# A change to a kernel

A Trainium2 kernel in raw Bass. Each change is traced through the code before it is run; then its result is given, and at the end why.

## The inputs

From the reference program:

~~~python
kernel_name = 'mk_gps_d1_gnn_r8_0a5db4'
~~~

The reference program's inputs, by name, type and shape:

~~~text
x: float32 [1250, 1024]
src: int32 [40000]
dst: int32 [40000]
L0_gnn_W_self0: float32 [1024, 1024]
L0_gnn_W_neigh0: float32 [1024, 1024]
L0_gnn_b0: float32 [1024]
L0_gnn_W_self1: float32 [1024, 1024]
L0_gnn_W_neigh1: float32 [1024, 1024]
L0_gnn_b1: float32 [1024]
L0_mix_Wq: float32 [1024, 1024]
L0_mix_Wk: float32 [1024, 1024]
L0_mix_Wv: float32 [1024, 1024]
L0_mix_proj: float32 [1024, 256]
L0_ffn_Wq: float32 [4, 1024, 1024]
L0_ffn_bq: float32 [4, 1024]
L0_ffn_Wk: float32 [4, 1024, 1024]
L0_ffn_bk: float32 [4, 1024]
L0_ffn_Wv: float32 [4, 1024, 1024]
L0_ffn_bv: float32 [4, 1024]
L0_ffn_Wg1: float32 [1024, 128]
L0_ffn_bg1: float32 [128]
L0_ffn_Wg2: float32 [128, 4]
L0_ffn_bg2: float32 [4]
L0_ffn_Wo: float32 [1024, 1024]
L0_ffn_bo: float32 [1024]
~~~

## The kernel

This version passes the check below. Parts that the changes do not touch are left out, as marked.

~~~python
import concourse.bass as bass
from concourse import mybir
from contextlib import ExitStack
class Count:
    def __init__(self):
        self.n, self.turn, self.per = 0, None, 0
    def add(self):
        self.n += 1
        return self.n if self.turn is None else self.turn * self.per + self.n
    def enter(self, turn, per):
        self.turn, self.per, self.start = turn, per, self.n
    def leave(self, turns):
        assert self.n - self.start == self.per, (self.n - self.start, self.per)
        self.turn, self.n = None, self.start + self.per * turns
def gps_layer_kernel(nc, x, src, dst, W_self0, W_neigh0, b0, W_self1, W_neigh1, b1,
                     mWq, mWk, mWv, proj, fWq, fbq, fWk, fbk, fWv, fbv, Wg1, bg1, Wg2, bg2,
                     Wo, bo, out, adj, base, y0hi, y0lo, s0T, x2d, qhi, qlo, khi, klo, vhi, vlo,
                     degrow):
    f32, f32r = mybir.dt.float32, mybir.dt.float32r
    bf16, f16, i32 = mybir.dt.bfloat16, mybir.dt.float16, mybir.dt.int32
    u32 = mybir.dt.uint32
    ALU, ACT, AX = mybir.AluOpType, mybir.ActivationFunctionType, mybir.AxisListType
    ds = bass.ds
    R, D = x.shape
    T = 125
    NT = R // T
    KB = D // 128
    E = src.shape[0]
    ET = E // T
    GE = 4
    NG = ET // GE
    RING = 4 * GE
    PF_ = proj.shape[1]
    PB = PF_ // 128
    DW = 32
    NW = -(-R // DW)
    AW = NW * DW
    KW = NT * DW
    NE = fWq.shape[0]
    H, HD = 16, 64
    WQ = 256
    NQ = D // WQ
    CH = [(0, 418), (418, 416), (834, 416)]
    CM = CH[0][1]
    HB = 4
    UN = 3 * NT
    LAG = 3
    SCORES_AT = [3 * t for t in range(NT)]
    ROWS_AT = [min(q + 3, UN - 1) for q in SCORES_AT]
    OUT_AT = [(4, 5, 7, 8, 10, 11), (4, 6, 7, 9, 10, 12), (5, 6, 8, 9, 10, 12)]
    OUT_STEPS = [(NT * (k + 1) - 1 + d, k, part) for k in range(3 * HB) for part, d in enumerate(OUT_AT[k % 3])]
    def output_steps(n, first, last):
        steps = [(k, part) for at_, k, part in OUT_STEPS if at_ == n or (last and n == HB * UN and at_ > n)]
        return steps + [(k - 3 * HB, part) for at_, k, part in OUT_STEPS if at_ - HB * UN == n and not first
                        and n < HB * UN]
    MG = [(0, 4), (4, 8), (8, NT)]
    SCH = [(0, 512), (512, 512), (1024, R - 1024)]
    SCALE = 0.125
    FAST_MAX = 4096.0
    assert R == NT * T and E == ET * T and ET == NG * GE and NW % 2 == 0
    ctx = ExitStack()
    with ctx:
        def sb(name, shape, dt=f32):
            return ctx.enter_context(nc.sbuf_tensor(name, shape, dt))
        def sem(name):
            return ctx.enter_context(nc.semaphore(name))
# ... lines 67 to 88 left out
        ARENA = 208160
# ... lines 90 to 93 left out
        def at(name, shape, dt, offset):
            return nc.alloc_sbuf_tensor_at(name, shape, dt, offset=base_at + offset)
        XTh = at("XTh", [128, KB, R], f32r, 0)
        XTl = at("XTl", [128, KB, R], f32r, 40000)
# ... lines 98 to 129 left out
        L = G0 + 32768
# ... lines 131 to 174 left out
        KH = [at(f"KH{i}", [128, R], f32r, place[i][0]) for i in range(HB)]
        QS = [at(f"QS{i}", [128, R], f32r, place[i][1]) for i in range(HB)]
        KM = [at(f"KM{i}", [HD + 2, R], f32r, place[i][2]) for i in range(HB)]
        QM = [at(f"QM{i}", [HD + 2, R], f32r, place[i][3]) for i in range(HB)]
        VS = [at(f"VS{i}", [T, NT, 2 * HD], f32r, V0 + 5120 * i) for i in range(2)]
        VL = [at(f"VL{i}", [T, NT, HD], f32r, V0 + 10240 + 2560 * i) for i in range(2)]
        EX = [at(f"EX{i}", [T, CM], f32, V0 + 15360 + 1696 * i) for i in range(3)]
        EH = [at(f"EH{i}", [T, CM], f32r, V0 + 20448 + 1696 * i) for i in range(4)]
        EL = [at(f"EL{i}", [T, CM], f32r, V0 + 27232 + 1696 * i) for i in range(4)]
        RB = at("RB", [HD, CM], f32, V0 + 34016)
        OB = [at(f"OB{i}", [128, CM], f32, V0 + 35712 + 1696 * i) for i in range(2)]
        MB = at("MB", [T, 2, HD + 2], f32r, V0 + 39104)
# ... lines 187 to 189 left out
        ps = ctx.enter_context(nc.psum_tensor("ps", [128, 8 * 512], f32))
        def bank(i, p=128, n=512, c=0):
            return ps[0:p, 512 * i + c:512 * i + c + n]
# ... lines 193 to 196 left out
        N, HI, STORED = {}, {}, {}
# ... lines 198 to 207 left out
        ST_END = st
        ORDER = ["Mq", "Mk", "KV", "Y0", "S0", "Y1", "S1", "Q", "K", "V", "O"]
        SIZE = dict(zip(names, tiles))
        def slot_free(ph, u, i):
            k = ORDER.index(ph)
            before = 0 if k == 0 else N[ORDER[k - 1]] + SIZE[ORDER[k - 1]] * (3 + u) // 4
            same = N[ph] + SIZE[ph] * (1 + u) // 4
            if isinstance(i, int):
                return (before, same)[i]
            return i * (same - before) + before
        WIN_Y0 = list(range(2, 2 * NT, 3))
        NS0 = NW // 2 - len(WIN_Y0)
        WIN_S0 = [list(range(j * NS0 // 12, (j + 1) * NS0 // 12)) for j in range(12)]
        assert len(WIN_Y0) % 2 == 0 and NS0 % 2 == 0
        WRDY = {k: 4 * i for i, k in enumerate(["Mq", "Mk", "Y0", "S0", "Y1", "S1", "Q", "K", "V", "O"])}
        s_const = sem("s_const")
# ... lines 224 to 235 left out
        s_acc = sem("s_acc")
# ... lines 237 to 248 left out
        s_degp = sem("s_degp")
        s_deg = sem("s_deg")
        s_slow = sem("s_slow")
        s_dinv = sem("s_dinv")
# ... lines 253 to 306 left out
        s_ao = sem("s_ao")
        s_aol = sem("s_aol")
        s_x2r = [sem(f"s_x2r{k}") for k in range(4)]
        s_bo = sem("s_bo")
        block = ctx.enter_context(nc.Block())
        xt = x.rearrange("(t p) c -> t p c", p=T)
        def wait_apart(eng, sem_, value):
            eng.wait_ge(sem_, value)
            if not isinstance(value, int):
                eng.sem_inc(s_passed, 1)
        def load_qk(eng, h):
            k, rows = h % HB, slice(h * HD, (h + 1) * HD)
            for d_, a_ in ((KH[k][0:HD], khi), (KH[k][HD:128], khi), (QS[k][0:HD], qhi), (QS[k][HD:128], qlo),
                           (KM[k][0:HD], klo), (QM[k][0:HD], qhi)):
                eng.dma_start(d_.bitcast(f32), a_[rows, :]).then_inc(s_qk[k] if h else s_qk_first, 16)
        @block.sync
        def _(sp):
# ... lines 324 to 328 left out
            for t in range(2 * NT):
                if t >= 2:
                    sp.wait_ge(s_xn if t < NT + 2 else s_xg, t - 1 if t < NT + 2 else t - 1 - NT)
                sp.dma_start(xs[:, t % 2, :], xt[t % NT, :, :]).then_inc(s_x[t % 2], 16)
                if t == 1:
                    sp.dma_start(raw[:, 0, :], src.rearrange("(p e) -> p e", p=NG)).then_inc(s_edges, 16)
                    sp.dma_start(raw[:, 1, :], dst.rearrange("(p e) -> p e", p=NG)).then_inc(s_edges, 16)
            sp.wait_ge(s_acc, N["KV"])
            sp.dma_start(b1B[:, :], b1.partition_broadcast(T)).then_inc(s_b1, 16)
            for t in range(NT + 1):
                if t < NT:
                    if t >= 2:
                        sp.wait_ge(s_done, 4 + N["NUM"] + 2 * (t - 1))
                    sp.dma_start(xr[:, t % 2, :], xt[t, :, :]).then_inc(s_xr[t % 2], 16)
                if t >= 1:
                    for c in range(2):
                        sp.wait_ge(s_done, 4 + N["NUM"] + 2 * (t - 1) + c + 1)
                        sp.dma_start(base[(t - 1) * T:t * T, 512 * c:512 * c + 512], bt2[:, c, :])\
                          .then_inc(s_bt[c], 16)
            def store_cols(ph, outs, tb):
                with sp.Fori(0, 2) as i:
                    for j in range(12):
                        u, b, c = j // 6, j // 3 % 2, j % 3
                        c0, cn = CH[c]
                        slot = (N[ph] + j) % 4
                        sp.wait_ge(s_done, i * 12 + (4 + N[ph] + j + 1))
                        for o_, t_ in zip(outs, tb):
                            dst_ = o_[ds(i * 512 + (2 * u + b) * 128, 128), c0:c0 + cn]
                            sp.dma_start(dst_, t_[:, slot, 0:cn]).then_inc(s_st[slot], 16)
            def store_rows(ph, outs, tb):
                with sp.Fori(0, 2) as i:
                    for j in range(2 * NT):
                        u, t = j // NT, j % NT
                        slot = (N[ph] + j) % 4
                        sp.wait_ge(s_done, i * (2 * NT) + (4 + N[ph] + j + 1))
                        for o_, t_ in zip(outs, tb):
                            sp.dma_start(o_[t * T:(t + 1) * T, ds(i * 512 + u * WQ, WQ)], t_[0:T, slot, 0:WQ])\
                              .then_inc(s_st[slot], 16)
            def stored(ph_next):
                for k in range(4):
                    sp.wait_ge(s_st[k], STORED[ph_next])
            store_rows("Y0", [y0hi, y0lo], y0t)
            store_cols("S0", [s0T], [s0t])
            stored("HT")
            y0v = [a.rearrange("(s p) c -> p s c", p=T) for a in (y0hi, y0lo)]
            for blk in range(KB):
                if blk >= 2:
                    sp.wait_ge(s_acc, N["HT"] + 3 * (blk - 1))
                for a_, d_ in zip(y0v, (y0sh, y0sl)):
                    sp.dma_start(d_[blk % 2][:, :, :].bitcast(f32), a_[:, :, blk * 128:(blk + 1) * 128])\
                      .then_inc(s_y0[blk % 2], 16)
                for c, (c0, cn) in enumerate(CH):
                    m = 3 * blk + c
                    if m >= 2:
                        sp.wait_ge(s_zt, m - 1)
                    elif m == 0:
                        sp.wait_ge(s_deg, len(CH))
                    sp.dma_start(s0c[:, m % 2, 0:cn], s0T[blk * 128:(blk + 1) * 128, c0:c0 + cn])\
                      .then_inc(s_s0[m % 2], 16)
                    if c != 1 and 2 <= blk < 2 + NT // 2:
                        b = 2 * (blk - 2) + c // 2
                        sp.dma_start(adj.rearrange("(b p) d -> p b d", p=T)[:, b:b + 1, :],
                                     adjr[:, b:b + 1, :].bitcast(f32)).then_inc(s_adj, 16)
                    if m == 5:
                        sp.wait_ge(s_dinv, 3)
                        sp.dma_start(degrow.rearrange("(a n) -> a n", a=1), deginvB[0:1, :]).then_inc(s_row, 16)
                        sp.wait_ge(s_row, 16)
                        with nc.allow_non_contiguous_dma(reason="one small column layout"):
                            sp.dma_start(deginv[:, :], degrow.rearrange("(t p) -> p t", p=T)).then_inc(s_row, 16)
            store_rows("S1", [base], [bs])
            stored("X2")
            sp.wait_ge(s_acc, N["X2"])
            sp.wait_ge(s_adj, 16 * NT)
            adv = adj.rearrange("(b p) d -> p b d", p=T)
            for t in range(NT + 1):
                if t < NT:
                    if t >= 2:
                        sp.wait_ge(s_acc, N["X2"] + 2 * (t - 1))
                    sp.dma_start(adt[t % 2][:, :, :].bitcast(f32), adv[:, :, t * T:t * T + 128])\
                      .then_inc(s_at[t % 2], 16)
                    if t >= 2:
                        sp.wait_ge(s_done, 4 + N["X2"] + 2 * (t - 1))
                    sp.dma_start(b2[:, t % 2, :], base[t * T:(t + 1) * T, :]).then_inc(s_b2[t % 2], 16)
                if t >= 1:
                    sp.wait_ge(s_done, 4 + N["X2"] + 2 * t)
                    sp.dma_start(x2d[(t - 1) * T:t * T, :], x2s[:, (t - 1) % 2, :]).then_inc(s_x2[(t - 1) % 2], 16)
                if t == 0:
                    sp.dma_start(wg1[:, :, :], Wg1.rearrange("(k p) n -> p k n", p=128)).then_inc(s_gw, 16)
                    sp.dma_start(wg2[:, :], Wg2).then_inc(s_gw, 16)
                    sp.dma_start(bgr[:, 0:NE], bg2.rearrange("(a n) -> a n", a=1)).then_inc(s_gw, 16)
                    with nc.allow_non_contiguous_dma(reason="one small column layout"):
                        sp.dma_start(bg1c[:, :], bg1.rearrange("(p a) -> p a", a=1)).then_inc(s_gw, 16)
            sp.wait_ge(s_acc, N["Q"])
            for k_, b_ in enumerate((fbq, fbk, fbv)):
                sp.dma_start(b3[:, k_, :], b_).then_inc(s_eb, 16)
            store_cols("Q", [qhi, qlo], ot2)
            store_cols("K", [khi, klo], ot2)
            store_rows("V", [vhi, vlo], ot2)
            stored("V")
            def load_v(h):
                k, cols = h % 2, slice(h * HD, (h + 1) * HD)
                for d_, a_ in ((VS[k][:, :, 0:HD], vhi), (VL[k][:, :, :], vlo)):
                    sp.dma_start(d_.bitcast(f32), a_.rearrange("(s p) c -> p s c", p=T)[:, :, cols])\
                      .then_inc(s_v[k], 16)
            sp.wait_ge(s_acc, N["O"])
# ... lines 434 to 452 left out
        def _(g):
# ... lines 454 to 458 left out
            g.affine_select(out=ident[:, :], in_=ident[:, :], compare_op=ALU.not_equal, fill=1.0,
                            base=0, pattern=[[-1, 128]], channel_multiplier=1).then_inc(s_const, 1)
            imp = dict(allow_small_or_imprecise_dtypes=True)
            g.iota(iot[:, :], pattern=[[1, KW]], base=0, channel_multiplier=0, **imp).then_inc(s_const, 1)
            g.iota(tk[:, :], pattern=[[KW, NW]], base=0, channel_multiplier=0, **imp).then_inc(s_const, 1)
# ... lines 464 to 468 left out
            def split_half(w, u, kh, hi_value):
                g.tensor_copy(Wh[u][:, 4 * kh:4 * kh + 4, :], w).then_inc(s_gp, 1)
                g.wait_ge(s_gp, hi_value)
                g.tensor_sub(Wl[u][:, 4 * kh:4 * kh + 4, :], w, Wh[u][:, 4 * kh:4 * kh + 4, :].bitcast(f32))\
                 .then_inc(s_wready, 1)
            def cols_(i, u):
                c0 = i * 512 + u * WQ
                return slice(c0, c0 + WQ) if isinstance(i, int) else ds(c0, WQ)
# ... lines 477 to 490 left out
            def mix_load(q, kh):
                wv = (mWq, mWk)[q // 4].rearrange("(k p) n -> p k n", p=128)
                g.dma_start(Wst[:, kh, :, :], wv[:, 4 * kh:4 * kh + 4, cols_(q % 4 // 2, q % 2)]).then_inc(s_w[kh], 16)
# ... lines 494 to 523 left out
            def expert_load(q, kh):
                wv = (fWq, fWk, fWv)[q // 4].rearrange("e (k p) n -> p e k n", p=128)
                for a, e in enumerate((e1, e2)):
                    g.dma_start(wst2[:, kh, a, :, :], wv[:, ds(e, 1), 4 * kh:4 * kh + 4, q % 4 * WQ:(q % 4 + 1) * WQ]
                                .rearrange("p e k n -> p (e k) n")).then_inc(s_we[kh], 16)
# ... lines 529 to 555 left out
            def odd_lows(i, hh):
                for q in range(UN):
                    n = hh * UN + q
                    if q % 2:
                        cn = CH[q // NT][1]
                        wait_apart(g, s_ex, i * (HB * UN) + (n + 1 + 2))
                        g.tensor_sub(EL[n % 4][:, 0:cn], EX[n % 3][:, 0:cn], EH[n % 4][:, 0:cn].bitcast(f32))\
                         .then_inc(s_el[1], 1)
# ... lines 564 to 571 left out
        def _(act):
            act.sem_inc(s_winev, 2)
            act.sem_inc(s_ex, 2)
            def highs(ph, loops, per, dst_of, bias_of=None, p=128, cols=None, uses=0, after=None):
                with act.Fori(0, loops) as i:
                    for j in range(per):
# ... lines 578 to 587 left out
            def window_out(w, u):
                wait_apart(act, s_win, w + 1)
                act.copy(adjr[:, :, ds(w * DW, DW)].bitcast(f32),
                         bank(4 + u, T, KW).rearrange("p (b d) -> p b d", d=DW)).then_inc(s_winev, 1)
            def transposed_hi(t, m):
                for b in range(2):
                    act.wait_ge(s_T, m(b))
                    act.copy(XTh[:, 4 * b:4 * b + 4, t], bank(4 + b, 128, 4 * T).rearrange("p (k n) -> p k n", n=T))\
                       .then_inc(s_Thi, 1)
            def feature_exp(m, p, n_):
                act.wait_ge(s_elm, m + 1)
                act.activation(elm[0:p, m % 2, 0:n_], elm[0:p, m % 2, 0:n_], ACT.Exp).then_inc(s_ele, 1)
            def weights_hi(q):
                for kh in range(2):
                    act.wait_ge(s_w[kh], 16 * (q + 1))
                    if kh == 0 and q >= 2:
                        act.wait_ge(s_acc, 2 * (q - 1))
                    act.copy(Wh[q % 2][:, 4 * kh:4 * kh + 4, :], Wst[:, kh, :, :]).then_inc(s_whi, 1)
# ... lines 606 to 649 left out
            def y0_windows(i, j):
                if j in WIN_Y0:
                    k = WIN_Y0.index(j)
                    window_out(act.snap(i * len(WIN_Y0) + k), k % 2)
# ... lines 654 to 666 left out
            for m in range(3 * KB):
                c0, cn = CH[m % 3]
                act.wait_ge(s_zt, m + 1)
                act.copy(XTh[:, m // 3, c0:c0 + cn], zt[:, m % 2, 0:cn]).then_inc(s_hh, 1)
            act.wait_ge(s_adj, 16 * NT)
            highs("Y1", 2, 2 * NT, lambda i, j: y1h[:, j % NT, ds(i * 512 + j // NT * WQ, WQ)], p=T, cols=lambda j: WQ)
# ... lines 673 to 702 left out
            def maxima_rows(i, h1, grp):
                t0, t1 = MG[grp]
                act.wait_ge(s_mt, i * (HB * NT) + (h1 * NT + t1))
                act.copy(QM[h1 % HB][HD:HD + 2, t0 * T:t1 * T], ps[HD:HD + 2, 3584:3584 + (t1 - t0) * T])\
                   .then_inc(s_mr, 1)
            def output_hi(i, k):
                h, (c0, cn) = k // 3, CH[k % 3]
                rows = slice(HD * (h % 2), HD * (h % 2) + HD)
                blk = i * (HB // 2) + h // 2
                act.wait_ge(s_ob, i * (3 * HB) + (k + 1 + 2))
                act.activation(XTh[rows, ds(blk, 1), c0:c0 + cn].rearrange("p a n -> p (a n)"), OB[k % 2][rows, 0:cn],
                               ACT.Identity, bias=qkvb[rows, ds(blk + 2 * KB, 1)]).then_inc(s_ao, 1)
            def heads(i, first, last):
                for n in range(HB * UN):
                    h, q = n // UN, n % UN
                    c, j = q // NT, q % NT
                    cn = CH[c][1]
                    for grp in range(3):
                        if q == min(ROWS_AT[MG[grp][1] - 1] + 1, UN - 1) and not (last and h == HB - 1):
                            maxima_rows(i, h + 1, grp)
                    src_ = bank(3 + n % 2, T, cn)
                    wait_apart(act, s_sc, i * (HB * UN) + (n + 1))
                    act.wait_ge(s_pv, i * (HB * UN) + (n + 1))
                    act.activation(EH[n % 4][:, 0:cn], src_, ACT.Exp, scale=SCALE).then_inc(s_eh, 1)
                    if last and h == HB - 1 and q >= 3 and (n - 3) % 2:
                        act.wait_ge(s_el[2], (q - 3) // 2 + 1)
                    else:
                        act.wait_ge(s_el[(n - 3) % 2], i * (HB * UN // 2) + ((n - 3) // 2 + 1 + 2))
                    act.activation(EX[n % 3][:, 0:cn], src_, ACT.Exp, scale=SCALE).then_inc(s_ex, 1)
                    for k, part in output_steps(n, first, last):
                        if part == 4:
                            output_hi(i, k)
                if last:
                    for k, part in output_steps(HB * UN, first, last):
                        if part == 4:
                            output_hi(i, k)
# ... lines 739 to 751 left out
        def _(dve):
# ... lines 753 to 757 left out
            def tick(ins):
                ins.then_inc(s_dve, 1)
                return own.add()
            def order(ins):
                dve.wait_ge(s_dve, tick(ins))
            def flat(a):
                return a.rearrange("p a n -> p (a n)")
# ... lines 765 to 773 left out
            def window_onehots(w):
# ... lines 775 to 779 left out
                with dve.Fori(0, cnt) as k:
                    col = dve.snap(at_tile, min_val=0, max_val=ET - GE)
                    r = dve.snap(((before + k) & (RING // GE - 1)) * GE, min_val=0, max_val=RING - GE)
                    dve.wait_ge(s_ohfree, (before + k) + 1)
                    ohs_, ohk_ = ohs[:, ds(r, GE), :], ohk[:, ds(r, GE), :]
                    slo_, key_ = slo[:, ds(col, GE)], key[:, ds(col, GE)]
# ... lines 786 to 791 left out
                dve.reg_add(tot, tot, cnt)
            def lows(ph, loops, per, hi_of, lo_of, bias_of=None, p=128, cols=None, before=None, own=None,
                     own_per=0):
                with dve.Fori(0, loops) as i:
# ... lines 796 to 810 left out
            def normalise(t, src_, dst_, done):
# ... lines 812 to 827 left out
                v_.tensor_scalar(dst_, src_, mean, rstd, ALU.subtract, ALU.mult).then_inc(done, 1)
            def transposed_lo(t, m, sums=None):
                for b in range(2):
                    dve.wait_ge(s_Thi, m(b))
                    a = bank(4 + b, 128, 4 * T).rearrange("p (k n) -> p k n", n=T)
                    if sums is not None:
                        v_.tensor_reduce(pooled[:, sums, 4 * b:4 * b + 4], a, AX.X, ALU.add).then_inc(s_dve, 1)
                        own.add()
                    v_.tensor_sub(XTl[:, 4 * b:4 * b + 4, t], a, XTh[:, 4 * b:4 * b + 4, t].bitcast(f32))\
                      .then_inc(s_Tlo, 1)
            def feature(m, a, p, n_, full, hi_, lo_):
                s = m % 2
                dve.wait_ge(*full)
                v_.tensor_scalar(elm[0:p, s, 0:n_], a, 0.0, None, ALU.min).then_inc(s_elm, 1)
                dve.wait_ge(s_ele, m + 1)
                ins = v_.scalar_tensor_tensor(elf[0:p, s, 0:n_], a, 0.0, elm[0:p, s, 0:n_], ALU.max, ALU.add)
                ins.then_inc(s_elf, 1)
                dve.wait_ge(s_elh, m + 1)
                v_.tensor_sub(lo_, elf[0:p, s, 0:n_], hi_.bitcast(f32)).then_inc(s_ell, 1)
            def x_tile(t):
                dve.wait_ge(s_x[t % 2], 16 * (t // 2 + 1))
                if t >= 2:
                    dve.wait_ge(s_T, 2 * (t - 1))
                normalise(t, xs[:, t % 2, :], xn[:, t % 2, :], s_xn)
# ... lines 852 to 886 left out
            def edge_bounds():
                dve.wait_ge(s_idxT, 1)
                tick(v_.tensor_copy(slo[:, :].rearrange("e (p g) -> e g p", g=GE),
                                    bank(4, T, ET).rearrange("e (g p) -> e g p", g=GE)))
                dve.wait_ge(s_idxT, 2)
                tick(v_.tensor_copy(key[:, :].rearrange("e (p g) -> e g p", g=GE),
                                    bank(5, T, ET).rearrange("e (g p) -> e g p", g=GE)))
                dve.wait_ge(s_idxT, 3)
                for a in range(2):
                    v_.tensor_reduce(bnd[:, a:a + 1], bank(6, NW, NG, a * NG), AX.X, ALU.max).then_inc(s_idx, 1)
            def window_bounds():
                dve.wait_ge(s_idxT, 4)
                order(v_.tensor_scalar(brow[:, 0, :], bank(7, 1, NW), -1.0, float(NG), ALU.mult, ALU.add))
                order(v_.tensor_sub(brow[:, 1, :], bank(7, 1, NW, NW), brow[:, 0, :]))
                order(v_.tensor_scalar(brow[:, 2, :], brow[:, 0, :], float(NG - 1), None, ALU.min))
                order(v_.tensor_scalar(brow[:, 3, :], brow[:, 1, :], 1.0, None, ALU.max))
                v_.tensor_copy(bint[:, :, :], brow[:, 2:4, :]).then_inc(s_bnd, 1)
# ... lines 904 to 954 left out
            def y0_windows(i, j):
                if j + 2 in WIN_Y0:
                    window_onehots(dve.snap(i * len(WIN_Y0) + WIN_Y0.index(j + 2)))
# ... lines 958 to 960 left out
            def column_sums(c0, n_):
                v_.tensor_reduce(degp[:, ds(c0, n_)], adjr[:, :, ds(c0, n_)].bitcast(f32).rearrange("p b d -> p d b"),
                                 AX.X, ALU.add).then_inc(s_degp, 1)
            dve.wait_ge(s_winev, 2 + 2 * len(WIN_Y0) - 1)
            column_sums(0, DW * (2 * len(WIN_Y0) - 1))
            with dve.Fori(0, 2) as i:
                for k in range(NS0):
                    w = dve.snap(i * NS0 + (2 * len(WIN_Y0) + k))
                    window_onehots(w)
                    dve.wait_ge(s_winev, i * NS0 + (2 + 2 * len(WIN_Y0) + k))
                    column_sums(dve.snap(i * (NS0 * DW) + (2 * len(WIN_Y0) + k - 1) * DW), DW)
            dve.wait_ge(s_winev, 2 + NW)
            column_sums((NW - 1) * DW, R - (NW - 1) * DW)
            for c, (c0, cn) in enumerate(CH):
                dve.wait_ge(s_deg, c + 1)
                v_.tensor_scalar(deginvB[:, c0:c0 + cn], bank((6, 7, 4)[c], 128, cn), 1.0, None, ALU.max)\
                  .then_inc(s_dve, 1)
# ... lines 978 to 984 left out
            for m in range(3 * KB):
                c0, cn = CH[m % 3]
                z = zt[:, m % 2, 0:cn]
                if m < 3:
                    dve.wait_ge(s_dinv, m + 1)
                dve.wait_ge(s_acc, N["HT"] + m + 1)
                order(v_.tensor_mul(z, bank((N["HT"] + m) % 4, 128, cn), deginvB[:, c0:c0 + cn]))
                dve.wait_ge(s_s0[m % 2], 16 * (m // 2 + 1))
                order(v_.tensor_add(z, z, s0c[:, m % 2, 0:cn]))
                v_.tensor_scalar(z, z, b0c[:, m // 3:m // 3 + 1], 0.0, ALU.add, ALU.max).then_inc(s_zt, 1)
                dve.wait_ge(s_hh, m + 1)
                v_.tensor_sub(XTl[:, m // 3, c0:c0 + cn], z, XTh[:, m // 3, c0:c0 + cn].bitcast(f32)).then_inc(s_done, 1)
            lows("Y1", 2, 2 * NT, lambda i, j: y1h[:, j % NT, ds(i * 512 + j // NT * WQ, WQ)].bitcast(f32),
                 lambda i, j: y1l[:, j % NT, ds(i * 512 + j // NT * WQ, WQ)], p=T, cols=lambda j: WQ)
# ... lines 999 to 1021 left out
            def combine(q4, kh, q):
                sa, sb_ = wst2[:, kh, 0, :, :], wst2[:, kh, 1, :, :]
                if isinstance(q4, int) and q4 + q == 0:
                    dve.wait_ge(s_we_first[kh], 32)
                else:
                    dve.wait_ge(s_we[kh], q4 * 32 + 32 * q)
                order(v_.tensor_scalar(sa, sa, wsel[:, 0:1], None, ALU.mult))
                v_.scalar_tensor_tensor(sa, sb_, wsel[:, 1:2], sa, ALU.mult, ALU.add).then_inc(s_comb, 1)
            dve.wait_ge(s_dve, own.n)
            order(v_.tensor_reduce(pool8[:, :], pooled[:, :, :].rearrange("p t k -> p k t"), AX.X, ALU.add))
            v_.tensor_scalar(pool8[:, :], pool8[:, :], 1.0 / R, None, ALU.mult).then_inc(s_pool, 1)
            order(v_.memset(gate[:, :], -3.0e38))
            dve.wait_ge(s_gw, 16 * 4)
# ... lines 1035 to 1041 left out
            dve.wait_ge(s_ghid, 2)
            order(v_.tensor_scalar(gate[:, 34:35], gate[:, 33:34], 1.0, None, ALU.add))
            order(v_.reciprocal(gate[:, 40:41], gate[:, 34:35]))
            order(v_.tensor_mul(gate[:, 41:42], gate[:, 33:34], gate[:, 40:41]))
# ... lines 1046 to 1061 left out
            for a, ph in enumerate(("Q", "K")):
                def next_quarter(i, j):
                    if j % 6 in (1, 2):
                        combine(i * 2, j % 6 - 1, 4 * a + j // 6 + 1)
                lows(ph, 2, 12, lambda i, j: ot2[0][:, (N[ph] + j) % 4, 0:CH[j % 3][1]],
                     lambda i, j: ot2[1][:, (N[ph] + j) % 4, 0:CH[j % 3][1]].bitcast(f32r),
                     bias_of=lambda i, j: qkvb[:, ds(i * 4 + (KB * a + j // 3), 1)], cols=lambda j: CH[j % 3][1],
                     before=next_quarter, own=own, own_per=4)
            for q in range(4):
                for t in range(NT):
                    if t in (1, 2) and q < 3:
                        combine(0, t - 1, 8 + q + 1)
                    j = q * NT + t
# ... lines 1075 to 1078 left out
            def maxima(i, m, first_bank=0):
                n = i * (HB * NT) + m
                dve.wait_ge(s_s, n + 1)
                v_.tensor_reduce(att_m[:, m % 2:m % 2 + 1], ps[0:T, 512 * first_bank:512 * first_bank + R], AX.X, ALU.max)\
                  .then_inc(s_mx, 1)
                dve.wait_ge(s_mx, n + 1)
                if m >= 2:
                    dve.wait_ge(s_mt, n - 1)
                order(v_.tensor_scalar(MB[:, m % 2, HD:HD + 1], att_m[:, m % 2:m % 2 + 1], -1.0, None, ALU.mult))
                v_.scalar_tensor_tensor(MB[:, m % 2, HD + 1:HD + 2], att_m[:, m % 2:m % 2 + 1], -1.0,
                                        MB[:, m % 2, HD:HD + 1].bitcast(f32), ALU.mult, ALU.subtract).then_inc(s_mb, 1)
            def output(i, k, part):
                h, cn = k // 3, CH[k % 3][1]
                rows = slice(HD * (h % 2), HD * (h % 2) + HD)
                if part == 0:
                    dve.wait_ge(s_pv, i * (HB * UN) + (NT * (k + 1) + 4))
                if part < 3:
                    a, b = cn * part // 3, cn * (part + 1) // 3
                    order(v_.reciprocal(RB[:, a:b], ps[HD:128, 2560 + 512 * (k % 2) + a:2560 + 512 * (k % 2) + b]))
                    return
                v_.tensor_mul(OB[k % 2][rows, 0:cn], bank(5 + k % 2, HD, cn), RB[:, 0:cn]).then_inc(s_ob, 1)
            def output_lo(i, k):
                h, (c0, cn) = k // 3, CH[k % 3]
                rows = slice(HD * (h % 2), HD * (h % 2) + HD)
                blk = i * (HB // 2) + h // 2
                dve.wait_ge(s_ao, i * (3 * HB) + (k + 1))
                v_.scalar_tensor_tensor(XTl[rows, ds(blk, 1), c0:c0 + cn].rearrange("p a n -> p (a n)"),
                                        OB[k % 2][rows, 0:cn], qkvb[rows, ds(blk + 2 * KB, 1)],
                                        XTh[rows, ds(blk, 1), c0:c0 + cn].rearrange("p a n -> p (a n)").bitcast(f32),
                                        ALU.add, ALU.subtract).then_inc(s_aol, 1)
            def outputs(i, n, first, last):
                for k, part in output_steps(n, first, last):
                    if part < 4:
                        output(i, k, part)
                    elif part == 5:
                        output_lo(i, k)
            def heads(i, first, last):
                for n in range(HB * UN):
                    h, q = n // UN, n % UN
                    cn = CH[q // NT][1]
                    last_head = last and h == HB - 1
                    if q in SCORES_AT and not last_head:
                        maxima(i, (h + 1) * NT + SCORES_AT.index(q))
                    if n % 2 == 0 or last_head:
                        dve.wait_ge(s_ex, i * (HB * UN) + (n + 1 + 2))
                        v_.tensor_sub(EL[n % 4][:, 0:cn], EX[n % 3][:, 0:cn], EH[n % 4][:, 0:cn].bitcast(f32))\
                          .then_inc(s_el[2 * (n % 2)], 1)
                    outputs(i, n, first, last)
                if last:
                    outputs(i, HB * UN, first, last)
            dve.wait_ge(s_fill, 1)
            for t in range(NT):
                maxima(0, t, 3 * (t % 2))
            heads(0, True, False)
            with dve.Fori(0, H // HB - 2) as i:
                own.enter(i, HB * (NT + 3 * 3))
                heads(dve.snap(i + 1), False, False)
            own.leave(H // HB - 2)
            heads(H // HB - 1, False, True)
            dve.wait_ge(s_bo, 16)
            with dve.Fori(0, 2) as i:
                own.enter(i, 2 * NT)
                for j in range(2 * NT):
                    slot, u, t = (N["O"] + j) % 4, j // NT, j % NT
                    dve.wait_ge(s_acc, i * (2 * NT) + (N["O"] + j + 1))
                    dve.wait_ge(s_x2r[slot], i * 80 + 16 * (j // 4 + 1))
                    dve.wait_ge(s_st[slot], i * 80 + (STORED["O"] + 16 * (j // 4)))
                    order(v_.tensor_add(ot[:, slot, :], bank(slot, T, WQ), x2r[:, slot, :]))
                    v_.tensor_add(ot[:, slot, :], ot[:, slot, :], boB[:, ds(i * 512 + u * WQ, WQ)]).then_inc(s_done, 1)
            own.leave(2)
        @block.tensor
        def _(pe):
            mm, tr = nc.tensor.matmul, nc.tensor.transpose
            pe.sem_inc(s_pv, 4)
            pe.sem_inc(s_ohfree, RING // GE)
            pe.wait_ge(s_const, 10)
            def three(dst_, ah, al, bh, bl, start, stop):
                mm(dst_, ah, bh, start=start, stop=False)
                mm(dst_, ah, bl, start=False, stop=False)
                return mm(dst_, al, bh, start=False, stop=stop)
            def wait_weights(i, ph, u):
                pe.wait_ge(s_wready, i * 4 + (2 * (WRDY[ph] + u + 1) + 2))
            def weights_stationary(ph, bh, bl, chunks, after=None):
                per = 4 * len(chunks)
                with pe.Fori(0, 2) as i:
                    for u in range(2):
                        wait_weights(i, ph, u)
                        for b in range(2):
                            for c, (c0, cn) in enumerate(chunks):
                                j = (2 * u + b) * len(chunks) + c
                                slot = (N[ph] + j) % 4
                                pe.wait_ge(s_done, i * per + (N[ph] + j + 1))
                                for k in range(KB):
                                    ins = three(bank(slot, 128, cn), Wh[u][:, k, b * 128:(b + 1) * 128],
                                                Wl[u][:, k, b * 128:(b + 1) * 128], bh[:, k, c0:c0 + cn],
                                                bl[:, k, c0:c0 + cn], k == 0, k == KB - 1)
                                ins.then_inc(s_acc, 1)
                                if after:
                                    after(i, j)
            def weights_moving(ph, ah, al, rows, count, after=None):
                per = 2 * count
                with pe.Fori(0, 2) as i:
                    for u in range(2):
                        wait_weights(i, ph, u)
                        for t in range(count):
                            j = u * count + t
                            slot = (N[ph] + j) % 4
                            pe.wait_ge(s_done, i * per + (N[ph] + j + 1))
                            for k in range(KB):
                                ins = three(bank(slot, rows, WQ), ah[:, k, t * rows:(t + 1) * rows],
                                            al[:, k, t * rows:(t + 1) * rows], Wh[u][:, k, :], Wl[u][:, k, :],
                                            k == 0, k == KB - 1)
                            ins.then_inc(s_acc, 1)
                            if after:
                                after(i, j)
            tot = pe.alloc_register("groups_pe")
            pe.reg_mov(tot, 0)
            def window(w, u):
                cnt = pe.value_load(bint[0:1, 1, ds(w, 1)], min_val=1, max_val=NG)
                before = pe.snap(tot, min_val=0, max_val=NW * NG)
                pe.wait_ge(s_winev, w + 1)
                acc = bank(4 + u, 128, KW)
                mm(acc, zw[:, :], iot[0:T, :], start=True, stop=False)
                with pe.Fori(0, cnt) as k:
                    r = pe.snap(((before + k) & (RING // GE - 1)) * GE, min_val=0, max_val=RING - GE)
                    pe.wait_ge(s_oh, (before + k) + 1)
                    ohs_, ohk_ = ohs[:, ds(r, GE), :], ohk[:, ds(r, GE), :]
                    for m in range(GE):
                        ins = mm(acc, ohs_[:, m, :], ohk_[:, m, :], start=False, stop=False)
                    ins.then_inc(s_ohfree, 1)
                mm(acc, zw[:, :], iot[0:T, :], start=False, stop=True).then_inc(s_win, 1)
                pe.reg_add(tot, tot, cnt)
            def transposes(src_, sem_):
                for b in range(2):
                    for k in range(4):
                        c0 = (4 * b + k) * 128
                        ins = tr(bank(4 + b, 128, T, k * T), src_[:, c0:c0 + 128], ident[0:T, 0:T])
                    ins.then_inc(sem_, 1)
            pe.wait_ge(s_proj, 17)
            for t in range(NT):
                if t < 8:
                    pe.wait_ge(s_wready, 2 * (t + 1) + 2)
                    for b in range(2):
                        j = 2 * t + b
                        pe.wait_ge(s_done, j + 1)
                        for k in range(KB):
                            ins = three(bank(j % 4, 128, PF_), Wh[t % 2][:, k, b * 128:(b + 1) * 128],
                                        Wl[t % 2][:, k, b * 128:(b + 1) * 128], prh[:, k, :], prl[:, k, :],
                                        k == 0, k == KB - 1)
                        ins.then_inc(s_acc, 1)
                pe.wait_ge(s_xn, t + 1)
                if t:
                    pe.wait_ge(s_Tlo, 2 * t)
                transposes(xn[:, t % 2, :], s_T)
            pe.wait_ge(s_done, 4 + N["GT"])
            pe.wait_ge(s_Tlo, 2 * NT)
            for t in range(1, NT + 2):
                if t <= NT:
# ... lines 1237 to 1239 left out
                    for k in range(KB):
                        ins = three(bank(6 + m % 2, T, PF_), XTh[:, k, m * T:t * T], XTl[:, k, m * T:t * T],
                                    Mkh[:, k, :], Mkl[:, k, :], k == 0, k == KB - 1)
                    ins.then_inc(s_kp, 1)
                if t >= 2:
# ... lines 1245 to 1247 left out
                    for k in range(KB):
                        dst_ = bank(k // 2, 128, PF_, PF_ * (k % 2))
                        ah, al = (a[m % 2][:, k * 128:(k + 1) * 128] for a in (xnh, xnl))
                        bh, bl = kph[:, m % 2, :], kpl[:, m % 2, :]
                        mm(dst_, ah, bh, start=m == 0 and k % 2 == 0, stop=False, skip_group_check=True)
                        mm(dst_, ah, bl, start=False, stop=False, skip_group_check=True)
                        ins = mm(dst_, al, bh, start=False, stop=m == NT - 1, skip_group_check=True)
                        if m == NT - 1 and k % 2:
                            ins.then_inc(s_acc, 1)
                            if k == KB - 1:
# ... lines 1258 to 1267 left out
            for j in range(PB * 3):
# ... lines 1269 to 1282 left out
                for k in range(KB):
                    ins = three(bank(n_ % 4, 128, cn), Mqh[:, k, pb * 128:(pb + 1) * 128],
                                Mql[:, k, pb * 128:(pb + 1) * 128], XTh[:, k, c0:c0 + cn], XTl[:, k, c0:c0 + cn],
                                k == 0, k == KB - 1)
                ins.then_inc(s_acc, 1)
# ... lines 1288 to 1310 left out
            for t in range(NT):
                rows = slice(t * T, (t + 1) * T)
                if t >= 2:
                    pe.wait_ge(s_done, 4 + N["NUM"] + 2 * (t - 2) + 1)
                for b in range(PB):
                    mm(bank(4 + t % 2, T, 2), qph[:, b, rows], onesr[:, :], start=b == 0, stop=False)
                    ins = mm(bank(4 + t % 2, T, 2), qpl[:, b, rows], onesr[:, :], start=False, stop=b == PB - 1)
                ins.then_inc(s_z, 1)
                for c in range(2):
                    n_ = N["NUM"] + 2 * t + c
                    pe.wait_ge(s_done, n_ + 1)
                    for b in range(PB):
                        ins = three(bank(n_ % 4, T, 512), qph[:, b, rows], qpl[:, b, rows],
                                    kvh[:, b, 512 * c:512 * c + 512], kvl[:, b, 512 * c:512 * c + 512],
                                    b == 0, b == PB - 1)
                    ins.then_inc(s_acc, 1)
            def y0_windows(i, j):
                if j in WIN_Y0:
                    k = WIN_Y0.index(j)
                    window(pe.snap(i * len(WIN_Y0) + k), k % 2)
            weights_moving("Y0", XTh, XTl, T, NT, after=y0_windows)
            def s0_windows(i, j):
                for k in WIN_S0[j]:
                    window(pe.snap(i * NS0 + (2 * len(WIN_Y0) + k)), k % 2)
            weights_stationary("S0", XTh, XTl, CH, after=s0_windows)
            pe.wait_ge(s_degp, 2 + 2 * NS0)
            for c, (c0, cn) in enumerate(CH):
                mm(bank((6, 7, 4)[c], 128, cn), ones[0:T, :], degp[:, c0:c0 + cn], start=True, stop=True)\
                    .then_inc(s_deg, 1)
            pe.wait_ge(s_slow, 1)
            slow_ = pe.value_load(slow[0:1, 0:1], min_val=0, max_val=1)
            def counts_product(dst_, ys, a, exact_first):
                n_s = len(ys)
                for s_i in range(n_s):
                    yh, yl, ad = ys[s_i]
                    for part, y_ in enumerate((yh, yl)):
                        y_, ad_ = (y_, ad) if exact_first else (y_.bitcast(f32), ad.bitcast(f32))
                        l_, r_ = (y_, ad_) if a else (ad_, y_)
                        ins = mm(dst_, l_, r_, start=s_i == 0 and part == 0, stop=s_i == n_s - 1 and part == 1)
                return ins
            def aggregate_cols(fast):
                for blk in range(KB):
                    for c, (c0, cn) in enumerate(CH):
                        m = 3 * blk + c
                        if c == 0:
                            pe.wait_ge(s_y0[blk % 2], 32 * (blk // 2 + 1))
                        pe.wait_ge(s_done, N["HT"] + m + 1)
                        ins = counts_product(bank((N["HT"] + m) % 4, 128, cn),
                                             [(y0sh[blk % 2][:, s, :], y0sl[blk % 2][:, s, :], adjr[:, s, c0:c0 + cn])
                                              for s in range(NT)], True, fast)
                        ins.then_inc(s_acc, 1)
            with pe.If(slow_ == 0):
                aggregate_cols(True)
            with pe.Else():
                aggregate_cols(False)
            pe.wait_ge(s_done, 4 + N["Y1"])
            weights_moving("Y1", XTh, XTl, T, NT)
            weights_moving("S1", XTh, XTl, T, NT)
            pe.wait_ge(s_done, 4 + N["S1"])
            def aggregate_rows(fast):
# ... lines 1371 to 1386 left out
            with pe.If(slow_ == 0):
                aggregate_rows(True)
            with pe.Else():
                aggregate_rows(False)
# ... lines 1391 to 1395 left out
            pe.wait_ge(s_ghid, 1)
            mm(bank(7, 1, NE), hid[:, :], wg2[:, :], start=True, stop=True).then_inc(s_gmm, 1)
            pe.wait_ge(s_pool, 3)
            mm(bank(6, NE, 128), gate[:, 52:56], ones[0:1, :], start=True, stop=True)
            mm(bank(7, 128, 2), ones[0:1, :], gate[:, 40:42], start=True, stop=True).then_inc(s_gmm, 1)
            pe.wait_ge(s_gate, 1)
            pe.wait_ge(s_eb, 16 * 3)
            pe.wait_ge(s_Tlo, 4 * NT)
            for a in range(3):
                for k in range(KB):
                    ins = mm(bank(6, 128, 1, a * KB + k), b3[:, a, k * 128:(k + 1) * 128], w4[:, 0:1], start=True, stop=True)
            ins.then_inc(s_gmm, 1)
            pe.wait_ge(s_gate, 2)
            weights_stationary("Q", XTh, XTl, CH)
            weights_stationary("K", XTh, XTl, CH)
            weights_moving("V", XTh, XTl, T, NT)
            def query_scores(i, m, first_bank=0):
                n, t, k = i * (HB * NT) + m, m % NT, m // NT % HB
# ... lines 1414 to 1416 left out
                if m == 0:
                    pe.wait_ge(s_qk_first, 96)
                elif t == 0:
                    pe.wait_ge(s_qk[k], i * 96 + 96 * (m // NT // HB + (1 if k else 0)))
                for c0, cn in SCH:
                    dst_ = ps[0:T, 512 * first_bank + c0:512 * first_bank + c0 + cn]
                    mm(dst_, QS[k][:, t * T:(t + 1) * T], KH[k][:, c0:c0 + cn], start=True, stop=False)
                    ins = mm(dst_, QS[k][0:HD, t * T:(t + 1) * T], KM[k][0:HD, c0:c0 + cn], start=False, stop=True)
                ins.then_inc(s_s, 1)
            def maxima_row(i, m):
                t = m % NT
                grp = [t in range(a, b) for a, b in MG].index(True)
                pe.wait_ge(s_mb, i * (HB * NT) + (m + 1))
                if t == MG[grp][0] and m:
                    pe.wait_ge(s_mr, i * (3 * HB) + (m // NT * 3 + grp))
                tr(bank(7, HD + 2, T, (t - MG[grp][0]) * T), MB[:, m % 2, :].bitcast(f32), ident[0:T, 0:T])\
                    .then_inc(s_mt, 1)
            def key_scores(i, n):
                k, q = n // UN, n % UN
                (c0, cn), j = CH[q // NT], q % NT
                keys = slice(j * T, (j + 1) * T)
                if q == 0:
                    pe.wait_ge(s_mr, i * (3 * HB) + 3 * (k + 1))
                pe.wait_ge(s_ex, i * (HB * UN) + (n + 1))
                mm(bank(3 + n % 2, T, cn), KH[k][:, keys], QS[k][:, c0:c0 + cn], start=True, stop=False)
                mm(bank(3 + n % 2, T, cn), KM[k][:, keys], QM[k][:, c0:c0 + cn], start=False, stop=True)\
                    .then_inc(s_sc, 1)
            def values(i, n, last):
                h, q = n // UN, n % UN
                cn, j = CH[q // NT][1], q % NT
                chunk = 3 * h + q // NT
                out_ = 5 + chunk % 2
                if q == 0:
                    pe.wait_ge(s_v[h % 2], i * (16 * HB) + 32 * (h // 2 + 1))
                if j == 0:
                    pe.wait_ge(s_ob, i * (3 * HB) + (chunk + 1))
                pe.wait_ge(s_eh, i * (HB * UN) + (n + 1))
                mm(bank(out_, 128, cn), VS[h % 2][:, j, :], EH[n % 4][:, 0:cn], start=j == 0, stop=False)
                mm(bank(out_, HD, cn), VL[h % 2][:, j, :], EH[n % 4][:, 0:cn], start=False, stop=False)
                if last and h == HB - 1 and n % 2:
                    pe.wait_ge(s_el[2], q // 2 + 1)
                else:
                    pe.wait_ge(s_el[n % 2], i * (HB * UN // 2) + (n // 2 + 1 + 2))
                mm(bank(out_, 128, cn), VS[h % 2][:, j, :], EL[n % 4][:, 0:cn], start=False, stop=j == NT - 1)\
                    .then_inc(s_pv, 1)
            def heads(i, first, last):
                for n in range(HB * UN + (LAG if last else 0)):
                    h, q = n // UN, n % UN
                    ahead = not (last and h == HB - 1) and n < HB * UN
                    if q in SCORES_AT and ahead:
                        query_scores(i, (h + 1) * NT + SCORES_AT.index(q))
                    if n < HB * UN:
                        key_scores(i, n)
                    if n >= LAG or not first:
                        values(i, n - LAG, last)
                    if q in ROWS_AT and ahead:
                        maxima_row(i, (h + 1) * NT + ROWS_AT.index(q))
            pe.wait_ge(s_done, 4 + N["O"])
            for t in range(NT):
                query_scores(0, t, 3 * (t % 2))
                if t:
                    maxima_row(0, t - 1)
            maxima_row(0, NT - 1)
            pe.wait_ge(s_fill, HB + 3)
            heads(0, True, False)
            with pe.Fori(0, H // HB - 2) as i:
                heads(pe.snap(i + 1), False, False)
            heads(H // HB - 1, False, True)
            pe.wait_ge(s_aol, 3 * H)
            weights_moving("O", XTh, XTl, T, NT)
_INS = ['x', 'src', 'dst', 'L0_gnn_W_self0', 'L0_gnn_W_neigh0', 'L0_gnn_b0', 'L0_gnn_W_self1', 'L0_gnn_W_neigh1',
        'L0_gnn_b1', 'L0_mix_Wq', 'L0_mix_Wk', 'L0_mix_Wv', 'L0_mix_proj', 'L0_ffn_Wq', 'L0_ffn_bq', 'L0_ffn_Wk',
        'L0_ffn_bk', 'L0_ffn_Wv', 'L0_ffn_bv', 'L0_ffn_Wg1', 'L0_ffn_bg1', 'L0_ffn_Wg2', 'L0_ffn_bg2', 'L0_ffn_Wo',
        'L0_ffn_bo']
_OUTS = [((1250, 1024), 'float32')]
_SCRATCH = [("adj", (1250, 1280)), ("base", (1250, 1024)), ("y0hi", (1250, 1024)), ("y0lo", (1250, 1024)),
            ("s0T", (1024, 1250)), ("x2d", (1250, 1024)),
            ("qhi", (1024, 1250)), ("qlo", (1024, 1250)), ("khi", (1024, 1250)), ("klo", (1024, 1250)), ("vhi", (1250, 1024)), ("vlo", (1250, 1024)),
            ("degrow", (1250,))]
def kernel(**inputs):
    import numpy as _np
    import concourse.bacc as _bacc
    from concourse import mybir as _mybir
    from concourse.bass_utils import run_bass_kernel_spmd as _run
    nc = _bacc.Bacc("TRN2", target_bir_lowering=False, num_devices=1)
    arrays, args = {}, []
    for name in _INS:
        a = _np.ascontiguousarray(inputs[name])
        arrays[f"in_{name}_dram"] = a
        args.append(nc.dram_tensor(f"in_{name}_dram", a.shape, _mybir.dt.from_np(a.dtype), kind="ExternalInput").ap())
    for i, (shape, dtype) in enumerate(_OUTS):
        dt = _mybir.dt.from_np(_np.dtype(dtype))
        args.append(nc.dram_tensor(f"out_{i}_dram", shape, dt, kind="ExternalOutput").ap())
    for name, shape in _SCRATCH:
        args.append(nc.dram_tensor(f"scratch_{name}", shape, _mybir.dt.float32, kind="Internal").ap())
    gps_layer_kernel(nc, *args)
    r = _run(nc, [arrays], core_ids=[0])
    got = tuple(r.results[0][f"out_{i}_dram"] for i in range(len(_OUTS)))
    return got[0]
~~~

## The check

Each version is built for the chip and then run in the instruction-level simulator with its race detector on. The run must end, and the outputs must be finite and agree with the reference within bounds. A version can fail by a data race, a semaphore race, a deadlock, NaN or inf, wrong values, a read of memory that it has not written, or a refusal by the build. The simulator fills memory that was never written with NaN and refuses most reads of bytes that still belong to an earlier tile.

## Change 1, to the kernel above

~~~diff
--- before.py
+++ after.py
@@ -371,20 +371,23 @@
             store_cols("S0", [s0T], [s0t])
             stored("HT")
             y0v = [a.rearrange("(s p) c -> p s c", p=T) for a in (y0hi, y0lo)]
-            for blk in range(KB):
-                if blk >= 2:
-                    sp.wait_ge(s_acc, N["HT"] + 3 * (blk - 1))
+            def load_y0(blk):
                 for a_, d_ in zip(y0v, (y0sh, y0sl)):
                     sp.dma_start(d_[blk % 2][:, :, :].bitcast(f32), a_[:, :, blk * 128:(blk + 1) * 128])\
                       .then_inc(s_y0[blk % 2], 16)
+            load_y0(0)
+            sp.wait_ge(s_deg, len(CH))
+            load_y0(1)
+            for blk in range(KB):
                 for c, (c0, cn) in enumerate(CH):
                     m = 3 * blk + c
                     if m >= 2:
                         sp.wait_ge(s_zt, m - 1)
-                    elif m == 0:
-                        sp.wait_ge(s_deg, len(CH))
                     sp.dma_start(s0c[:, m % 2, 0:cn], s0T[blk * 128:(blk + 1) * 128, c0:c0 + cn])\
                       .then_inc(s_s0[m % 2], 16)
+                    if c == 0 and 1 <= blk < KB - 1:
+                        sp.wait_ge(s_acc, N["HT"] + 3 * blk)
+                        load_y0(blk + 1)
                     if c != 1 and 2 <= blk < 2 + NT // 2:
                         b = 2 * (blk - 2) + c // 2
                         sp.dma_start(adj.rearrange("(b p) d -> p b d", p=T)[:, b:b + 1, :],
@@ -1175,7 +1178,7 @@
                                 ins.then_inc(s_acc, 1)
                                 if after:
                                     after(i, j)
-            def weights_moving(ph, ah, al, rows, count, after=None):
+            def weights_moving(ph, ah, al, rows, count, after=None, before=None):
                 per = 2 * count
                 with pe.Fori(0, 2) as i:
                     for u in range(2):
@@ -1184,6 +1187,8 @@
                             j = u * count + t
                             slot = (N[ph] + j) % 4
                             pe.wait_ge(s_done, i * per + (N[ph] + j + 1))
+                            if before:
+                                before(t)
                             for k in range(KB):
                                 ins = three(bank(slot, rows, WQ), ah[:, k, t * rows:(t + 1) * rows],
                                             al[:, k, t * rows:(t + 1) * rows], Wh[u][:, k, :], Wl[u][:, k, :],
@@ -1482,8 +1487,9 @@
             with pe.Fori(0, H // HB - 2) as i:
                 heads(pe.snap(i + 1), False, False)
             heads(H // HB - 1, False, True)
-            pe.wait_ge(s_aol, 3 * H)
-            weights_moving("O", XTh, XTl, T, NT)
+            def chunks_written(t):
+                pe.wait_ge(s_aol, 3 * (H - 1) + [(t + 1) * T <= c0 + cn for c0, cn in CH].index(True) + 1)
+            weights_moving("O", XTh, XTl, T, NT, before=chunks_written)
 _INS = ['x', 'src', 'dst', 'L0_gnn_W_self0', 'L0_gnn_W_neigh0', 'L0_gnn_b0', 'L0_gnn_W_self1', 'L0_gnn_W_neigh1',
         'L0_gnn_b1', 'L0_mix_Wq', 'L0_mix_Wk', 'L0_mix_Wv', 'L0_mix_proj', 'L0_ffn_Wq', 'L0_ffn_bq', 'L0_ffn_Wk',
         'L0_ffn_bk', 'L0_ffn_Wv', 'L0_ffn_bv', 'L0_ffn_Wg1', 'L0_ffn_bg1', 'L0_ffn_Wg2', 'L0_ffn_bg2', 'L0_ffn_Wo',
~~~

### Trace

1. The hunks in diff order.
 - Sync queue: the y0 pair load becomes `load_y0(blk)`. It touches `y0sh`/`y0sl`, `s_y0[0..1]`, and waits on `s_deg` and `s_acc`. Blocks 0 and 1 load before the loop; block blk+1 loads after the first `s0c` load of block blk, for blk 1..6.
 - PE `weights_moving` gains `before=None`, called as `before(t)` after the `s_done` wait.
 - PE phase O: the single `wait_ge(s_aol, 3 * H)` becomes a wait per row tile t. It touches `XTh`, `XTl`, PSUM banks 0..3 and `s_aol`.

2. Is every block still loaded once, in order? Before the loop come 0 and 1. Inside, `1 <= blk < KB - 1` with KB = 8 gives blk 1..6, which loads 2..7. Each issues two DMAs of 16, so `s_y0[0]` reaches 32, 64, 96, 128 for blocks 0, 2, 4, 6, and `s_y0[1]` does the same for 1, 3, 5, 7. PE waits for `32 * (blk // 2 + 1)`, for instance 96 at block 5. All counts match.

3. Does a load overwrite a buffer that PE still reads? `load_y0(blk+1)` fills buffer (blk-1)%2, last read by block blk-1. The items of that block are m = 3blk-3..3blk-1, so it is over at `s_acc` = N["HT"] + 3blk, which is the value waited for. At blk=1, block 2 waits for N+3 (block 0 finished). At blk=4, block 5 waits for N+12. At blk=6, block 7 waits for N+18. The old code used 3*(blk-1) for the block being loaded, which gives the same numbers. The Trainium skill's tensor engine page says matmuls complete in program order, so the increment on the last matmul of an item covers the earlier ones.

4. Could two loads on one `s_y0` semaphore fill each other's count? The DMA page warns of that for DMAs in flight together. Block 2 is issued only after `s_acc` N+3, and PE passes its wait for 32 before item 0. So the first 32 increments can only be block 0's. The two DMAs of one block share a count, but the wait is for both in full.

5. Can the sync queue now lock up? At blk it has issued `s0c` for m = 3blk and waits for item 3blk-1 on PE. That item needs `s_done` >= N["HT"] + 3blk, and with the offset of 4 this means DVE items through 3blk-5 are finished. Their `s0c` loads are already issued, and so is y0 block blk-1. At blk=1, item 2 needs only `s_done` N+3 and y0 block 0. At blk=6, item 17 needs DVE item 13, and its `s0c` has long been issued. The `s_dinv` block at m == 5 comes after the blk=1 load and depends on DVE's work after `s_deg`, with no dependence on y0 block 2. No cycle forms.

6. `load_y0(1)` formerly also sat behind `s_zt` >= 1, met at m = 2. Does that lost wait matter? It still follows `s_deg` >= 3. Those three matmuls read `degp`, after PE's wait on `s_degp` for every column sum, which itself follows the last window evacuation. Window one-hots, `iot`, `zw` uses and ACT's `adjr` writes are therefore over. What runs between `s_deg` 3 and `s_zt` 1 includes the `deginvB` work, the rest of lines 978-984, the item 0 product and whatever gpsimd does with weights. The `s0T` and y0 stores are covered by `stored("HT")`. The layout of `y0sh[1]`/`y0sl[1]` and lines 978-984 are left out, so an overlap with such scratch cannot be examined; no printed line shows one.

7. The `s0c` and adjacency lines: m=0 still follows the `s_deg` wait, and m>=2 still follows `s_zt` m-1. The `adj` store condition and its counts are untouched. After the loop, Y1's writes come behind PE's finished aggregation, which waited for y0 block 7. Nothing is left in flight.

8. The O waits. `CH` ends at 418, 834 and 1250. For t=0..2 the tile ends at 125, 250, 375, giving index 0 and value 3*15+1 = 46. For t=3..5 it ends at 500, 625, 750, giving 47. For t=6..9 it ends at 875..1250, giving 48; `1250 <= 1250` holds, so `index(True)` is found. Tile 3 reads columns 375..499, across chunks 0 and 1, and 47 covers both.

9. Does count 46 really mean chunk 0 of head 15? `output_lo` increments once per chunk. Within a group, part 5 of k falls at n = 10k+20 for k%3 = 0, and at 10k+21 otherwise. For k=9 that is 110. For k=10 it is 121, deferred to the tail at n = 120; k=11 follows in the same tail, listed in k order. Spill-over from an earlier group goes first, at small n. So increments arrive in global chunk order, and 46, 47, 48 are head 15's chunks. `output_lo` writes `XTl` after waiting on `s_ao`, so ACT's `XTh` write is covered too. Heads 0..14 are all counted before it.

10. The old wait for 48 protected more than `XTh`: O uses banks 0..3, and bank 3 holds key scores that ACT reads. Can PE now write bank 3 under an ACT read? PE first passes `values` of n=119. In the last head DVE makes every low, after `s_ex`. PE waits `s_el[0]` >= 180+59+3 = 242 for n=118 (2 initial + 4*60 = 242), and `s_el[2]` >= 29//2+1 = 15 for n=119. That second low follows `s_ex` for n=119, so both exponentials of the last steps have finished reading banks 3 and 4.

11. Banks 0..2 were read by `maxima`. The last one feeds `maxima_row(159)`, whose `s_mb` wait precedes the last head's tail on PE. Outputs still pending for k=10 and k=11 read banks 5 and 6, which O never touches. The PSUM page's bank rule is kept.

12. What may early O items let loose? `s_acc` can reach N["O"]+1..4 before output 48. Item j=4 needs `s_done` N["O"]+5, meaning DVE has finished O item 0, which lies after all `outputs` in DVE program order. The weight reuse threshold within O is N["O"]+10 or later (`slot_free`, size 40), by which time attention is over. DVE's `ot` writes come after its own tail. Sync lines 434-452 are left out, so their use of the first four counts cannot be read.

13. Deadlock over `s_aol`? DVE's tail needs `s_pv` for already issued values and `s_ao` from ACT, nothing from O. For `s_pv` at k=11 the value is i*120 + 124 with i=3, thus 484 = 4+480, which PE supplies before O. In the `Fori`, trip 1 repeats waits for 46..48 on a counter standing at 48 and passes. Every increment of `s_aol` comes from DVE in order, so no foreign increment can meet the wait.

14. Python side: `before` is a parameter, `chunks_written` closes over `CH`, `T` and `H`, and the other `weights_moving` calls leave it None. No operand changes, so legality is unaffected.

15. Weighing: no printed line gives a fault. The riskiest new access is O writing bank 3 early, closed by the `s_el[2]` wait in `values`; next is `load_y0(1)`, held by `sp.wait_ge(s_deg, len(CH))`. What doubt remains is in the unseen layout and lines 434-452 and 978-984. The forecast is a pass.

Verdict before the run: it passes the check (chance of passing: 86 in 100).

### Result

The version passed the check.

## Why change 1 passed

A near version failed with a data race:

~~~text
RaceCondition: Single-core race (core 0)
WRITE(y0sh1_107) without proper synchronization with prior op READ(ohk_73) which is PE instruction #3594, but this WRITE is only synchronized with PE instructions through #3592. The current op is SDMA packets on HWDGE queue of SP (qSPDynamicHW) engines 0,1,2,3,4 (#161 on engine 0).
Prior Instruction I-18771 :  PE Matmult out=[dt.float32@ps_set+2048:[[4096, 128], [1, 320]]] in=[dt.bfloat16@ohk_73_set:R[PE_tmp_18763][[5120, 125], [1, 320]], dt.bfloat16@ohs_72_set:R[PE_tmp_18769][[2048, 125], [1, 128]]] start_tensor_calc=False stop_tensor_calc=False tile_size=(128, 128) tile_position=(0, 0) 
[cut]
~~~

From that version to this one:

~~~diff
--- before.py
+++ after.py
@@ -377,4 +377,5 @@
                       .then_inc(s_y0[blk % 2], 16)
             load_y0(0)
+            sp.wait_ge(s_deg, len(CH))
             load_y0(1)
             for blk in range(KB):
@@ -383,6 +384,4 @@
                     if m >= 2:
                         sp.wait_ge(s_zt, m - 1)
-                    elif m == 0:
-                        sp.wait_ge(s_deg, len(CH))
                     sp.dma_start(s0c[:, m % 2, 0:cn], s0T[blk * 128:(blk + 1) * 128, c0:c0 + cn])\
                       .then_inc(s_s0[m % 2], 16)
~~~

The easiest place to break is the early load of y0 block 1. The message shows that `y0sh1_107` shares bytes with `ohk_73`, the one-hot ring read by PE's window matmuls.

In "S0", `after(i, j)` issues windows after an item's `s_acc` increment. The last windows therefore follow the last product that the "S0" stores wait for, and `stored("HT")` does not cover them. The near version ran `load_y0(1)` with only that cover. Its SP write was ordered with PE through #3592, while the `ohk` read was #3594.

The passing version puts `sp.wait_ge(s_deg, len(CH))` before `load_y0(1)`. PE issues the three `s_deg` matmuls after every window, and the skill's tensor engine page says matmuls complete in program order, so three increments imply that all one-hot reads are over. In the kernel before the change, the same wait at m == 0 preceded block 1's load. Moving it up still protects the first `s0c` load.

Later loads keep the old reuse thresholds: block 2 waits for N["HT"] + 3 and block 7 for N["HT"] + 18.

In phase O, tiles wait for 46, 47 or 48 increments of `s_aol`, in chunk order. The `s_el` waits in `values` put the last ACT reads of banks 3 and 4 before O's first matmul.

On a chip. No chip run of this version is shown, and a pass in the simulator leaves that open.

The trace in hindsight. The forecast was right. Step 6 decided it: it held `load_y0(1)` behind `s_deg` and so behind the window one-hots. It rested partly on the left-out layout; the near version's message now names the overlap as `y0sh1_107` with `ohk_73`. The pass settles, for the simulator, the open doubts about lines 978-984 and 434-452.

Recounted and matching: the `s_acc` thresholds 3 and 18 past N["HT"], `s_aol` 46/47/48, `s_el[0]` 242, `s_el[2]` 15, `s_pv` 484, and output steps 110 and 121.

To carry over. When a prefetch is moved ahead of a wait, find every earlier reader of the destination's bytes, including work issued after the last product whose semaphore the queue has already met, and check that a remaining wait comes after all of it.
